# A change to a kernel

A Trainium2 kernel in Tile for eight cores. Each change is traced through the code before it is run; then its result is given, and at the end why.

## The inputs

From the reference program:

~~~python
kernel_name = 'mk_sandwich_d2_jaxref_r8_72d48a'
~~~

The reference program's inputs, by name, type and shape, before any split over the cores:

~~~text
L0_attn_x: bfloat16 [8, 512, 128]
L0_attn_ln1_w: bfloat16 [6, 128]
L0_attn_ln1_b: bfloat16 [6, 128]
L0_attn_wq: bfloat16 [6, 128, 128]
L0_attn_wk: bfloat16 [6, 128, 128]
L0_attn_wv: bfloat16 [6, 128, 128]
L0_attn_wo: bfloat16 [6, 128, 128]
L0_attn_bo: bfloat16 [6, 128]
L0_attn_ln2_w: bfloat16 [6, 128]
L0_attn_ln2_b: bfloat16 [6, 128]
L0_attn_w1: bfloat16 [6, 128, 512]
L0_attn_w2: bfloat16 [6, 512, 128]
L0_ffn_W_fc: bfloat16 [512, 128]
L0_ffn_W_proj: bfloat16 [128, 512]
L1_attn_Win: bfloat16 [128, 128]
L1_attn_bin_: bfloat16 [128]
L1_attn_A_log: bfloat16 [128, 64]
L1_attn_B: bfloat16 [128, 64]
L1_attn_C: bfloat16 [128, 64]
L1_attn_Dp: bfloat16 [128]
L1_attn_dt: bfloat16 [128]
L1_attn_Wout: bfloat16 [128, 128]
L1_attn_bout: bfloat16 [128]
L1_ffn_W_r: bfloat16 [128, 128]
L1_ffn_W_k: bfloat16 [128, 128]
L1_ffn_W_v: bfloat16 [128, 128]
L1_ffn_mu_r: bfloat16 [128]
L1_ffn_mu_k: bfloat16 [128]
~~~

## The kernel

This version passes the check below.

~~~python
import math
import numpy as np
import ml_dtypes
import concourse.bass as bass
import concourse.tile as tile
from concourse import mybir
F = mybir.ActivationFunctionType
A = mybir.AluOpType
AX = mybir.AxisListType
BF = mybir.dt.bfloat16
F32 = mybir.dt.float32
F32R = mybir.dt.float32r
DEPTH = 6
FILLS4 = (4, 2, 0, 4, 0)
FILLS0 = (6, 3, 4, 0, 12)
TF = (4, 3)
FILLS = (4, 2, 0, 4, 0)
NLIM, QLIM = 70.0, 12.0
GROUP = [list(range(8))]
SH = ("core_a", "core_b", "hbm")
def input_shard_spec():
    return {
        "L0_attn_x": (SH, None, None),
        "L1_attn_A_log": (SH, None),
        "L1_attn_B": (SH, None),
        "L1_attn_C": (SH, None),
        "L1_attn_Dp": (SH,),
        "L1_attn_dt": (SH,),
    }
def _spike_thresholds():
    def count(y):
        m, c = 0.0, 0
        for _ in range(5):
            m = 0.9 * m + y - (1.0 if m > 1.0 else 0.0)
            c += m > 1.0
        return c
    th = []
    for k in range(1, 6):
        lo, hi = 0.0, 4.0
        for _ in range(80):
            mid = 0.5 * (lo + hi)
            lo, hi = (lo, mid) if count(mid) >= k else (mid, hi)
        th.append(hi)
    return th
def _consts():
    bf = ml_dtypes.bfloat16
    eye = np.eye(128, dtype=np.float32)
    cen = eye - 1.0 / 128
    blk = np.kron(np.eye(8), np.ones((16, 16))).astype(np.float32)
    small = np.concatenate([eye, cen, blk, 0.5 * cen, np.kron(np.eye(8), np.ones((16, 1)))], axis=1).astype(bf)
    p = np.arange(128)
    f = np.arange(512)
    l = 4 * p[:, None] + np.arange(4)[None, :]
    th = 2 * np.pi * (f + 0.25) / 512
    ang = l[:, :, None] * th[None, None, :]
    fwd = np.stack([np.cos(ang), np.sin(ang)], axis=1).reshape(128, 2 * 4 * 512).astype(bf)
    fp = (np.arange(4)[None, :] * 128 + p[:, None])
    lc = 4 * (np.arange(512) % 128) + np.arange(512) // 128
    ang2 = (2 * np.pi * (fp + 0.25) / 512)[:, :, None] * lc[None, None, :]
    inv = (np.stack([np.cos(ang2), np.sin(ang2)], axis=1) / 512).reshape(128, 2 * 4 * 512).astype(bf)
    return small, fwd, inv
def kernel(tc, ins, outs):
    nc = tc.nc
    small_np, fwd_np, inv_np = _consts()
    small_d = nc.inline_tensor(small_np, name="c_small")
    fwd_d = nc.inline_tensor(fwd_np, name="c_fwd")
    inv_d = nc.inline_tensor(inv_np, name="c_inv")
    TH = _spike_thresholds()
    H2 = range(2)
    with (
        tc.sbuf_pool(name="cst", bufs=1) as cst,
        tc.sbuf_pool(name="wrk", bufs=2) as wrk,
        tc.psum_pool(name="ps", bufs=1) as ps,
        nc.allow_low_precision(reason="bf16 branches"),
        nc.allow_non_contiguous_dma("weights"),
    ):
        V, S, G, T = nc.vector, nc.scalar, nc.gpsimd, nc.tensor
        def mm(out, lhsT, rhs, start=True, stop=True, **k):
            return T.matmul(out, lhsT, rhs, start=start, stop=stop, skip_group_check=True, **k)
        def bank(name, dt=F32, w=512):
            return ps.tile([128, w], dt, name=name, tag="w", bufs=5)
        def bgbank(name, dt=F32, w=512):
            return ps.tile([128, w], dt, name=name, tag="bg", bufs=1)
        def flat(ap):
            return ap.rearrange("p a b -> p (a b)")
        S.preload_act_table_set("natural_log_exp_and_others")
        def D(out, in_):
            nc.sync.dma_start(out=out, in_=in_)
        def D3(out, in_):
            nc.gpsimd.dma_start(out=out, in_=in_)
        x0 = cst.tile([128, 4, 128], BF, name="x0")
        small = cst.tile([128, 520], BF, name="small")
        I, C, BLK, CH, HB = small[:, 0:128], small[:, 128:256], small[:, 256:384], small[:, 384:512], small[:, 512:520]
        rowsA = cst.tile([12, 128], BF, name="rowsA")
        rowsB = cst.tile([18, 128], BF, name="rowsB")
        rowsC = cst.tile([3, 128], BF, name="rowsC")
        wqkv = cst.tile([128, 6, 3, 128], BF, name="wqkv")
        wo2 = cst.tile([128, 6, 5, 128], BF, name="wo2")
        w1 = cst.tile([128, 6, 512], BF, name="w1")
        L = lambda n: ins["L0_attn_" + n]
        D(x0[:], ins["L0_attn_x"][0].rearrange("(p t) c -> p t c", t=4))
        D(small[:], small_d[:, :])
        D3(rowsA[0:6, :], L("ln1_w")[:, :])
        D3(rowsA[6:12, :], L("ln1_b")[:, :])
        for j, n in enumerate(("wq", "wk", "wv")):
            D(wqkv[:, 0, j, :], L(n)[0])
        D3(rowsB[0:6, :], L("ln2_w")[:, :])
        D3(rowsB[6:12, :], L("ln2_b")[:, :])
        D3(rowsB[12:18, :], L("bo")[:, :])
        D(w1[:, 0, :], L("w1")[0])
        D(wo2[:, 0, 0, :], L("wo")[0])
        D(wo2[:, 0, 1:5, :], L("w2")[0].rearrange("(b f) c -> f b c", b=4))
        for j, n in enumerate(("wq", "wk", "wv")):
            D(wqkv[:, 1:6, j, :], L(n)[1:6].rearrange("i p c -> p i c"))
        D(w1[:, 1:6, :], L("w1")[1:6].rearrange("i p c -> p i c"))
        D(wo2[:, 1:6, 0, :], L("wo")[1:6].rearrange("i p c -> p i c"))
        for i in range(1, DEPTH):
            D(wo2[:, i, 1:5, :], L("w2")[i].rearrange("(b f) c -> f b c", b=4))
        ssm = cst.tile([8, 3, 2, 64], BF, name="ssm")
        dtt = cst.tile([8, 2], BF, name="dtt")
        dpr = cst.tile([1, 16], BF, name="dpr")
        binr = cst.tile([1, 128], BF, name="binr")
        for k, n in enumerate(("A_log", "B", "C")):
            D3(ssm[:, k], ins["L1_attn_" + n].rearrange("(h d) n -> d h n", h=2))
        D3(dtt[:], ins["L1_attn_dt"][:].rearrange("(h d) -> d h", h=2))
        D(dpr[:], ins["L1_attn_Dp"][:].unsqueeze(0))
        D(binr[:], ins["L1_attn_bin_"][:].unsqueeze(0))
        for k, n in enumerate(("L1_attn_bout", "L1_ffn_mu_r", "L1_ffn_mu_k")):
            D(rowsC[k:k + 1, :], ins[n][:].unsqueeze(0))
        fcw = cst.tile([128, 4, 128], BF, name="fcw")
        D(fcw[:], ins["L0_ffn_W_fc"].rearrange("(b f) c -> f b c", b=4))
        pjw = cst.tile([128, 512], BF, name="pjw")
        D(pjw[:], ins["L0_ffn_W_proj"][:, :])
        sq5 = cst.tile([128, 5, 128], BF, name="sq5")
        for k, n in enumerate(("L1_attn_Win", "L1_attn_Wout", "L1_ffn_W_r", "L1_ffn_W_k", "L1_ffn_W_v")):
            D(sq5[:, k], ins[n][:, :])
        fwd = cst.tile([128, 2, 4, 512], BF, name="fwd")
        D(fwd[:].rearrange("p a b c -> p (a b c)"), fwd_d[:, :])
        inv = cst.tile([128, 2, 4, 512], BF, name="inv")
        D(inv[:].rearrange("p a b c -> p (a b c)"), inv_d[:, :])
        def const(name, v, dt=F32, w=1):
            t = cst.tile([128, w], dt, name=name)
            V.memset(t[:], v)
            return t
        oc = const("oc", 1.0 / 128, BF)
        o1 = const("o1", 1.0, BF, 128)
        nth = cst.tile([128, 5], F32, name="nth")
        for k in range(5):
            V.memset(nth[:, k:k + 1], -float(TH[k]))
        If = cst.tile([128, 128], F32, name="If")
        bqs = cst.tile([128, 6, 2], F32, name="bqs")
        bs = cst.tile([128, 4, 6], F32, name="bs")
        mv = cst.tile([128, 4, 2], F32, name="mv")
        lv0 = cst.tile([128, 4], F32, name="lv0")
        rs0 = cst.tile([128, 4], F32, name="rs0")
        h0 = cst.tile([128, 4, 128], F32R, name="h0")
        Ir = cst.tile([128, 128], F32R, name="Ir")
        Z = [ps.tile([128, 512], F32, name=f"Z{h}", tag="Z", bufs=2) for h in H2]
        def input_ln():
            for h in H2:
                sl = slice(2 * h, 2 * h + 2)
                for t in (2 * h, 2 * h + 1):
                    V.bn_stats(bs[:, t, :], x0[:, t, :])
                for t in (2 * h, 2 * h + 1):
                    V.bn_aggr(mv[:, t, :], bs[:, t, :])
                S.activation(lv0[:, sl], mv[:, sl, 1], F.Ln, bias=1e-5)
                S.activation(rs0[:, sl], lv0[:, sl], F.Exp, scale=-0.5)
            V.tensor_copy(Ir[:], I)
            for t in range(4):
                V.tensor_scalar(h0[:, t, :], x0[:, t, :], mv[:, t, 0:1], rs0[:, t:t + 1], op0=A.subtract, op1=A.mult)
        def enter():
            for h in H2:
                for t in range(2):
                    mm(Z[h][:, t * 128:t * 128 + 128], h0[:, 2 * h + t, :], Ir[:], start=t == 0)
        ZA = [z[:, 0:256] for z in Z]
        def columns(rows, n, name):
            v = cst.tile([128, n], F32, name=name)
            b = cst.tile([128, n], BF, name=name + "b")
            box = []
            def pe():
                box.append(bank(name + "_p", BF, 1024))
                T.transpose(box[0][:, 0:n], rows[:], I[0:n, 0:n])
            def dve():
                V.tensor_copy(v[:], box[0][:, 0:n])
                V.tensor_copy(b[:], box[0][:, 0:n])
            return v, b, pe, dve
        vA, vAb, vA_pe, vA_dve = columns(rowsA, 12, "vA")
        vB, vBb, vB_pe, vB_dve = columns(rowsB, 18, "vB")
        vC, vCb, vC_pe, vC_dve = columns(rowsC, 3, "vC")
        last = [None]
        def table(name):
            ld = S.preload_act_table_set(name)
            tc.add_manual_dep(ld.ins, last[0].ins.name, mybir.DependencyInfo(mybir.DependencyClass.NoSync, mybir.DependencyReason.DATA))
        def fill(n):
            if n:
                spare = bank("spare")
                for _ in range(n):
                    mm(spare[:, 0:128], I, C)
        def lns(srcs, cb=None, outs_=(None, None), fine=False, e=1e-5, slot=lambda n: None, fills=(0, 0), lead=0, mid=0, after=None):
            cp, sq, r, lv, rs, res = [], [], [], [], [], []
            for h in H2:
                sq.append(wrk.tile([128, 256], BF, name="sq", tag=f"sq{h}"))
                S.activation(sq[h][:], srcs[h], F.Square, bias=0.0 if cb is None else cb)
            slot("c")
            for h in H2:
                cp.append(wrk.tile([128, 256], F32 if fine else BF, name="cp", tag=f"cp{h}{fine}"))
                if cb is None:
                    V.tensor_copy(cp[h][:], srcs[h])
                else:
                    V.tensor_scalar(cp[h][:], srcs[h], cb, None, op0=A.add)
            for h in H2:
                r.append(bank("lnr"))
                for _ in range(0 if h else lead):
                    mm(r[0][:, 0:128], I, C)
                for t in range(2):
                    mm(r[h][:, 256 + t:257 + t], sq[h][:, t * 128:t * 128 + 128], oc[:])
                if h == 0:
                    slot("p")
                    slot("d")
                    fill(mid)
            if not slot("q"):
                fill(fills[0])
            for h in H2:
                lv.append(wrk.tile([128, 2], F32, name="lv", tag=f"lv{h}"))
                S.activation(lv[h][:], r[h][:, 256:258], F.Ln, bias=e)
                rs.append(wrk.tile([128, 2], F32R if fine else BF, name="rs", tag=f"rs{h}{fine}"))
                last[0] = S.activation(rs[h][:], lv[h][:], F.Exp, scale=-0.5)
            slot("a")
            for h in H2:
                for t in range(2):
                    mm(r[h][:, t * 128:t * 128 + 128], rs[h][:, t:t + 1].to_broadcast([128, 128]), Ir[:] if fine else I)
            if not slot("b") and not after:
                fill(fills[1])
            if after:
                after()
            for h in H2:
                o = outs_[h]
                if o is None:
                    o = wrk.tile([128, 256], F32R if fine else BF, name="xn", tag=f"xn{h}{fine}")[:]
                a, b = cp[h][:], r[h][:, 0:256]
                if len(o.shape) == 3:
                    a, b = (v.rearrange("p (a b) -> p a b", a=2) for v in (a, b))
                V.tensor_tensor(o, a, b, op=A.mult)
                res.append(o)
            return res
        P = [{} for _ in range(DEPTH)]
        def row_sums(i):
            P[i]["sm"] = wrk.tile([128, 5], F32, name="sm")
            V.tensor_reduce(P[i]["sm"][:], wo2[:, i], axis=AX.X, op=A.add)
        def prep_pool(i):
            if i:
                prep_wf(i)
                prep_w1(i)
            prep_wo(i)
            if not i:
                prep_w1(i)
        def prep_w1(i):
            w1f = P[i]["w1f"] = cst.tile([128, 512], BF, name=f"w1f{i}")
            G.tensor_scalar(w1f[:], w1[:, i], vB[:, i:i + 1], 0.99, op0=A.mult, op1=A.mult)
        def prep_wo(i):
            d = P[i]
            woc = cst.tile([128, 5, 128], BF, name=f"woc{i}")
            smm = wrk.tile([128, 5], F32, name="smm")
            if "sm" in d:
                G.tensor_scalar(smm[:], d.pop("sm")[:], 1.0 / 128, 1.0, op0=A.mult, op1=A.mult)
            else:
                tr = wrk.tile([128, 5, 128], F32, name="tr")
                src, k, at = wo2[:, i], 64, 0
                while k >= 1:
                    dst = tr[:, :, at:at + k]
                    G.tensor_tensor(dst, src[:, :, 0:k], src[:, :, k:2 * k], op=A.add)
                    src, at, k = dst, at + k, k // 2
                G.tensor_scalar(smm[:].unsqueeze(2), src, 1.0 / 128, 1.0, op0=A.mult, op1=A.mult)
            G.tensor_tensor(woc[:], wo2[:, i], smm[:].unsqueeze(2).to_broadcast([128, 5, 128]), op=A.subtract)
            d["woc"] = woc
        def prep_wf(i):
            wf = cst.tile([128, 3, 128], BF, name=f"wf{i}")
            (V if i == 0 else G).tensor_scalar(flat(wf[:]), flat(wqkv[:, i]), vA[:, i:i + 1], 1.0, op0=A.mult, op1=A.mult)
            P[i]["wf"] = wf
        def u1a(i):
            pb = P[i]["pb"] = bank("pq")
            for k, w in enumerate((0, 2)):
                mm(pb[:, k:k + 1], wqkv[:, i, w, :], vAb[:, 6 + i:7 + i], start=k == 0)
        def u1b(i):
            if "pb" not in P[i]:
                P[i]["pb"] = bank("pq")
            pb = P[i]["pb"]
            for b in range(4):
                mm(pb[:, 2 + b:3 + b], w1[:, i, b * 128:b * 128 + 128], vBb[:, 6 + i:7 + i], start=i == 0 and b == 0)
        def u1(i):
            u1a(i)
            u1b(i)
        def u2a(i):
            V.tensor_copy(bqs[:, i], P[i]["pb"][:, 0:2])
            if i == 0:
                P[i].pop("pb")
        def u2b(i):
            pb = P[i].pop("pb")
            b1 = cst.tile([128, 4], F32, name=f"b1{i}")
            V.tensor_scalar(b1[:], pb[:, 2:6], 0.99, None, op0=A.mult)
            bb = cst.tile([128, 5], BF, name=f"bb{i}")
            V.tensor_copy(bb[:, 0:1], bqs[:, i, 1:2])
            V.tensor_copy(bb[:, 1:5], pb[:, 2:6])
            P[i].update(b1=b1, bb=bb)
        def u2(i):
            u2a(i)
            u2b(i)
        def u3(i):
            pl, bb, woc = P["bg"], P[i]["bb"], P[i]["woc"]
            mm(pl[:, 256:257], woc[:, 0, :], bb[:, 0:1], start=False)
            mm(pl[:, 256:257], C, vBb[:, 12 + i:13 + i], start=False)
            for b in range(4):
                mm(pl[:, 257:258], woc[:, 1 + b, :], bb[:, 1 + b:2 + b], start=False)
        def u4(i):
            pl = P["bg"]
            P[i]["ca"] = cst.tile([128, 1], BF if i else F32, name=f"ca{i}")
            P[i]["cf"] = cst.tile([128, 1], BF, name=f"cf{i}")
            V.tensor_copy(P[i]["ca"][:], pl[:, 256:257])
        def u4b(i):
            pl, d = P["bg"], P[i]
            if i:
                V.tensor_scalar(d["cf"][:], pl[:, 257:258], 0.01, None, op0=A.mult)
            else:
                V.scalar_tensor_tensor(d["cf"][:], pl[:, 257:258], 0.01, d["ca"][:], op0=A.mult, op1=A.add)
        def shift(c):
            for h in H2:
                mm(ZA[h], I, c[:, 0:1].to_broadcast([128, 256]), start=False)
        def u5(i):
            pt = P[i]["pt"] = bgbank("pt", BF, 1024)
            for b in range(4):
                T.transpose(pt[:, b * 128:b * 128 + 128], w1[:, i, b * 128:b * 128 + 128], I)
        def u6(i):
            w1t = P[i]["w1t"] = cst.tile([128, 512], BF, name=f"w1t{i}")
            S.activation(w1t[:], P[i].pop("pt")[:, 0:512], F.Copy)
        def u7(i):
            for b in range(4):
                mm(P["bg"][:, 0:128], P[i]["w1t"][:, b * 128:b * 128 + 128], P[i]["woc"][:, 1 + b, :], start=b == 0)
        def u8(i):
            lin = P[i]["lin"] = cst.tile([128, 128], BF, name=f"lin{i}")
            V.tensor_scalar(lin[:], P["bg"][:, 0:128], vB[:, i:i + 1], 0.01, op0=A.mult, op1=A.mult)
        P = dict(enumerate(P))
        vs = [cst.tile([128, 2, 128], BF, name=f"vs{h}") for h in H2]
        plan = {}
        def layer(i, safe=False, fills=FILLS):
            def at(where):
                def go(eng=""):
                    fs = () if safe else plan.pop((i, where + eng), ())
                    for f in fs:
                        f()
                    return len(fs)
                return go
            d = P[i]
            wf = d["wf"]
            xs = lns(ZA, None, slot=at("ln1"), fills=fills, lead=2 if i else 0)
            if safe:
                km = wrk.tile([128, 3], F32, name="km")
                for h in H2:
                    kT = bank("kT")
                    mm(kT[:, 0:256], wf[:, 1, :], xs[h])
                    V.tensor_reduce(km[:, h:h + 1], kT[:, 0:256], axis=AX.X, op=A.max, negate=True)
                V.tensor_tensor(km[:, 2:3], km[:, 0:1], km[:, 1:2], op=A.min)
                dk = wrk.tile([128, 128], BF, name="dk")
                V.tensor_scalar(dk[:], I, km[:, 2:3], None, op0=A.mult)
                dq = wrk.tile([128, 128], BF, name="dq")
                V.tensor_scalar(dq[:], I, bqs[:, i, 0:1], None, op0=A.mult)
            kq, vp, ek, eq = [], [], [], []
            for h in H2:
                kq.append(bank("kq"))
                vp.append(bank("vp"))
                eq.append(wrk.tile([128, 256], BF, name="eq", tag=f"eq{h}"))
                ek.append(wrk.tile([128, 256], BF, name="ek", tag=f"ek{h}"))
                q, x = kq[h], xs[h]
                mm(q[:, 256:512], wf[:, 0, :], x)
                for t in range(2):
                    mm(q[:, t * 128:t * 128 + 128], x[:, t * 128:t * 128 + 128], wf[:, 1, :], start=False)
                    if safe:
                        mm(q[:, t * 128:t * 128 + 128], o1[:], dk[:], start=False)
                if safe:
                    qt = bank("qt")
                    for t in range(2):
                        mm(qt[:, t * 128:t * 128 + 128], x[:, t * 128:t * 128 + 128], wf[:, 0, :], start=t == 0)
                        mm(qt[:, t * 128:t * 128 + 128], o1[:], dq[:], start=False)
                    nm = wrk.tile([128, 16], F32, name="nm")
                    V.tensor_reduce(nm[:], qt[:, 0:256].rearrange("p (a b) -> p a b", b=16), axis=AX.X, op=A.max, negate=True)
                    nme = wrk.tile([128, 16, 16], BF, name="nme")
                    V.tensor_copy(nme[:], nm[:].unsqueeze(2).to_broadcast([128, 16, 16]))
                    for t in range(2):
                        mm(q[:, 256 + t * 128:384 + t * 128], flat(nme[:, 8 * t:8 * t + 8, :]), I, start=False)
                for t in range(2):
                    mm(vp[h][:, t * 128:t * 128 + 128], x[:, t * 128:t * 128 + 128], wf[:, 2, :], start=t == 0)
            at("mid")("d")
            for h in H2:
                S.activation(eq[h][:], kq[h][:, 256:512], F.Exp, bias=bqs[:, i, 0:1])
                V.tensor_copy(flat(vs[h][:]), vp[h][:, 0:256])
            for h in H2:
                S.activation(ek[h][:], kq[h][:, 0:256], F.Exp)
            def sums(h):
                for t in range(2):
                    mm(vp[h][:, 256 + 8 * t:264 + 8 * t], eq[h][:, t * 128:t * 128 + 128], HB, start=t == 0)
            def spread(h):
                for t in range(2):
                    mm(vp[h][:, t * 128:t * 128 + 128], flat(x_[h][:, 8 * t:8 * t + 8, :]), I, start=False)
            cx = bank("cx")
            def context(h):
                for t in range(2):
                    mm(cx[:, 0:128], vs[h][:, t, :], ek[h][:, t * 128:t * 128 + 128], start=h == 0 and t == 0)
                for t in range(2):
                    mm(cx[:, 128:129], ek[h][:, t * 128:t * 128 + 128], o1[:, 0:1], start=False)
            fill(fills[4])
            sums(0)
            at("mid")("p")
            sums(1)
            at("mid")("q")
            context(0)
            context(1)
            x_, r_ = [], []
            for h in H2:
                r_.append(wrk.tile([128, 16], F32, name="rq", tag=f"rq{h}"))
                V.reciprocal(r_[h][:], vp[h][:, 256:272])
            for h in H2:
                x_.append(wrk.tile([128, 16, 16], BF, name="rse", tag=f"rse{h}"))
            V.tensor_copy(x_[0][:], r_[0][:].unsqueeze(2).to_broadcast([128, 16, 16]))
            S.activation(x_[1][:], r_[1][:].unsqueeze(2).to_broadcast([128, 16, 16]), F.Copy)
            at("post")("d")
            cm = wrk.tile([128, 128], BF, name="cm")
            V.tensor_tensor(cm[:], cx[:, 0:128], BLK, op=A.mult)
            rk = wrk.tile([128, 1], F32, name="rk")
            V.reciprocal(rk[:], cx[:, 128:129])
            at("post")("e")
            spread(0)
            spread(1)
            fill(fills[2])
            mm(cx[:, 256:384], cm[:], d["woc"][:, 0, :], start=False)
            if not at("z")():
                fill(fills[3])
            if i:
                shift(d["ca"])
            M = wrk.tile([128, 128], BF, name="M")
            S.activation(M[:], cx[:, 256:384], F.Copy, scale=rk[:, 0:1])
            for h in H2:
                n_ = wrk.tile([128, 256], BF, name="qn", tag=f"qn{h}")
                V.tensor_tensor(n_[:], eq[h][:], vp[h][:, 0:256], op=A.mult)
                mm(ZA[h], M[:], n_[:], start=False)
            at("late")("d")
            xs = lns(ZA, None if i else d["ca"][:, 0:1], slot=at("ln2"), fills=fills, after=lambda: shift(d["cf"]), lead=6)
            hss = [[], []]
            def hidden(h, b):
                hp = bank("hp")
                mm(hp[:, 0:256], d["w1f"][:, b * 128:b * 128 + 128], xs[h])
                hs = wrk.tile([128, 256], BF, name="hs", tag=f"hs{h}", bufs=4)
                if b % 2:
                    V.tensor_scalar(hs[:], hp[:, 0:256], d["b1"][:, b:b + 1], 0.0, op0=A.add, op1=A.max)
                else:
                    S.activation(hs[:], hp[:, 0:256], F.Relu, bias=d["b1"][:, b:b + 1])
                hss[h].append(hs)
            def back(h, bs):
                for b in bs:
                    mm(ZA[h], d["woc"][:, 1 + b, :], hss[h][b][:], start=False)
            for b in range(4):
                hidden(0, b)
            hidden(1, 0)
            hidden(1, 1)
            hidden(1, 2)
            mm(ZA[0], d["lin"][:], xs[0], start=False)
            hidden(1, 3)
            back(0, range(4))
            mm(ZA[1], d["lin"][:], xs[1], start=False)
            back(1, range(4))
            at("end")("p")
            at("end")("e")
            at("end")("g")
            at("end")("d")
        R = {}
        def flip(src, n, name, dt=BF):
            def pe():
                p = R[name + "p"] = bank(name + "_p", BF, 1024)
                for k in range(n):
                    T.transpose(p[:, k * 128:k * 128 + 128], src(k), I)
            def act():
                o = R[name] = cst.tile([128, n * 128], dt, name=name)
                S.activation(o[:], R.pop(name + "p")[:, 0:n * 128], F.Copy)
            return pe, act
        def out_pe():
            p = R["po"] = bank("po")
            mm(p[:, 0:128], sq5[:, 1, :], C)
            mm(p[:, 128:129], C, vCb[:, 0:1], start=False)
            mm(p[:, 256:384], o1[0:1, :], binr[:], start=False)
        def out_act():
            p = R.pop("po")
            for name, sl, w, dt in (("woutT", slice(0, 128), 128, BF), ("boutc", slice(128, 129), 1, BF), ("binb", slice(256, 384), 128, BF)):
                R[name] = cst.tile([128, w], dt, name=name)
                S.activation(R[name][:], p[:, sl], F.Copy)
        def mix_pool():
            R["mixes"] = []
            for k, at in ((1, 1), (2, 2)):
                wt = R["s4"][:, at * 128:at * 128 + 128]
                a = cst.tile([128, 128], BF, name=f"mixa{k}")
                G.tensor_scalar(a[:], wt, vC[:, k:k + 1], 1.0, op0=A.mult, op1=A.mult)
                om = cst.tile([128, 1], F32, name=f"om{k}")
                G.tensor_scalar(om[:], vC[:, k:k + 1], -1.0, 1.0, op0=A.mult, op1=A.add)
                b = cst.tile([128, 128], BF, name=f"mixb{k}")
                G.tensor_scalar(b[:], wt, om[:, 0:1], 1.0, op0=A.mult, op1=A.mult)
                R["mixes"].append((a, b))
        def k0_pool():
            io = R["io"] = cst.tile([128, 128], F32, name="io")
            G.iota(io[:], [[4, 128]], base=0, channel_multiplier=0, allow_small_or_imprecise_dtypes=True)
            R["wq4"] = cst.tile([128, 8, 2, 4], F32R, name="wq4")
            G.tensor_scalar(R["wq4"][:].rearrange("p a b c -> p (a b c)"), io[:, 0:64], 0.0, 1.0, op0=A.mult, op1=A.mult)
            R["pwe"] = cst.tile([128, 8, 128], F32R, name="pwe")
        def k1_act():
            a1 = R["a1"] = cst.tile([8, 2, 64], F32, name="a1")
            S.activation(a1[:], ssm[:, 0], F.Exp, scale=-1.0)
            dtb = dtt[:].unsqueeze(2).to_broadcast([8, 2, 64])
            ld = R["ld"] = cst.tile([8, 2, 2, 64], F32, name="ld")
            cb = cst.tile([8, 2, 64], F32, name="cb")
            G.tensor_tensor(cb[:], ssm[:, 1], ssm[:, 2], op=A.mult)
            G.tensor_tensor(ld[:, 1], cb[:], dtb, op=A.mult)
            G.tensor_tensor(ld[:, 0], a1[:], dtb, op=A.mult)
        def k2_pe():
            p = R["ltp"] = bank("lt_p")
            for k in range(2):
                T.transpose(p[:, 8 * k:8 * k + 8], R["ld"][:, k].rearrange("d h n -> d (h n)"), If[0:8, 0:8])
            mm(p[:, 16:32], o1[0:1, :], dpr[:], start=False)
        def k3_dve():
            lt = R["lt"] = cst.tile([128, 32], F32, name="lt")
            p = R.pop("ltp")
            V.tensor_copy(lt[:], p[:, 0:32])
            R["lneg"] = cst.tile([128, 8], F32, name="lneg")
            V.tensor_scalar(R["lneg"][:], p[:, 0:8], -1.0, None, op0=A.mult)
        def k4_act(ks):
            def go():
                for k in ks:
                    S.activation(R["pwe"][:, k], R["io"][:], F.Exp, scale=R["lneg"][:, k:k + 1])
            return go
        def k5_act():
            eq4 = cst.tile([128, 4, 8], F32, name="eq4")
            for q in range(4):
                S.activation(eq4[:, q, :], R["lt"][:, 0:8], F.Exp, scale=-float(q))
            for hh in range(2):
                sl = slice(64 * hh, 64 * hh + 64)
                for q in range(4):
                    G.tensor_tensor(R["wq4"][sl, :, hh, q], eq4[sl, q, :], R["lt"][sl, 8:16], op=A.mult)
        kk = cst.tile([128, 4, 16], BF, name="kk")
        def k6_pe(dds):
            for dd in dds:
                mm(P["bg"][:, 384 + dd * 8:392 + dd * 8], R["pwe"][:, dd, :], R["wq4"][:, dd].rearrange("p a b -> p (a b)"), start=False)
        def k7_dve(d0):
            V.tensor_copy(kk[:].rearrange("p q (h d) -> p d h q", h=2)[:, d0:d0 + 4], P["bg"][:, 384 + 8 * d0:416 + 8 * d0].rearrange("p (d h q) -> p d h q", h=2, q=4))
        kmine = cst.tile([128, 128], BF, name="kmine")
        def k8_pe(cs):
            def go():
                p = R["kfp"] = bank("kf_p")
                for fb in range(4):
                    for q in range(4):
                        mm(p[:, fb * 16:fb * 16 + 16], fwd[:, cs, q, fb * 128:fb * 128 + 128], kk[:, q, :], start=q == 0)
            return go
        def k9_dve(cs):
            def go():
                p = R.pop("kfp")
                if cs:
                    V.tensor_copy(kmine[:, 64:128], p[:, 0:64])
                else:
                    dp = R["lt"][:, 16:32].unsqueeze(1).to_broadcast([128, 4, 16])
                    V.tensor_tensor(kmine[:, 0:64].rearrange("p (a b) -> p a b", a=4), p[:, 0:64].rearrange("p (a b) -> p a b", a=4), dp, op=A.add)
            return go
        kall = cst.tile([128, 8, 128], BF, name="kall")
        def kshare():
            with tc.collective(replica_groups=GROUP, shared_outs=[kall[:]], sems=1) as cc:
                (rk_,) = cc.sems
                n_ = cc.remote_dma_broadcast_einops(kall[:], kmine[:], remote_sem=rk_, repeat="R p f -> S p R f")
                cc.wait_inc(rk_, n_, acquire=[kall[:]])
        g4 = cst.tile([128, 4], F32, name="g4")
        gi = cst.tile([1, 1], mybir.dt.int32, name="gi")
        def g1_pool():
            R["sqw"] = cst.tile([128, 6, 256], BF, name="sqw")
            for i in range(DEPTH):
                w = flat(P[i]["wf"][:])[:, 0:256]
                G.tensor_tensor(R["sqw"][:, i], w, w, op=A.mult)
            gb = R["gb"] = cst.tile([128, 6], F32, name="gb")
            G.tensor_tensor(gb[:], bqs[:, :, 0], bqs[:, :, 0], op=A.mult)
            G.tensor_scalar(gb[:], gb[:], 1.0 / QLIM**2, 1.0, op0=A.mult, op1=A.mult)
        def g2_pe():
            p = R["gp"] = bank("gp")
            for i in range(DEPTH):
                for k in range(2):
                    mm(p[:, 2 * i + k:2 * i + k + 1], R["sqw"][:, i, k * 128:k * 128 + 128], o1[:, 0:1], start=i == 0 and k == 0)
        def g3_dve():
            V.tensor_reduce(g4[:, 0:1], R["gb"][:], axis=AX.X, op=A.max)
            V.tensor_reduce(g4[:, 1:2], R.pop("gp")[:, 0:12], axis=AX.X, op=A.max)
            V.scalar_tensor_tensor(g4[:, 3:4], g4[:, 1:2], 128.0 / NLIM**2, g4[:, 0:1], op0=A.mult, op1=A.max)
        def g4_pe():
            T.transpose(P["bg"][0:1, 384:512], g4[:, 3:4], If[:])
        def g5_dve():
            g1 = cst.tile([1, 1], F32, name="g1")
            V.tensor_reduce(g1[:], P["bg"][0:1, 384:512], axis=AX.X, op=A.max)
            V.tensor_scalar(gi[:], g1[:], 1.0, None, op0=A.is_gt)
        def branch_on():
            R["unsafe"] = nc.values_load(gi[0:1, 0:1], min_val=0, max_val=1)
        def bg():
            P["bg"] = bgbank("pl")
        def go(i, where, *fs):
            plan.setdefault((i, where), []).extend(fs)
        U = lambda f, i: (lambda: f(i))
        for j in range(DEPTH):
            if j + 1 < DEPTH:
                go(j, "ln1p" if j else "endp", U(u1, j + 1))
                go(*((j, "midd") if j else (1, "ln1c")), U(u2, j + 1))
                go(j, "endp", U(u5, j + 1))
            go(j, "ln1a", U(u6, j))
            go(j, "midp" if j else "z", bg, U(u7, j))
            go(j, "midq" if j else "z", U(u3, j))
            go(j, "postd" if j else "lated", U(u4, j))
            go(j, "poste" if j else "lated", U(u4b, j))
            go(j, "ln2d", U(u8, j))
        go(0, "ln1q", U(u1b, 0), U(u5, 0))
        go(0, "midd", U(row_sums, 0), U(prep_pool, 0), U(u2b, 0))
        go(0, "ln2d", U(prep_wf, 1), U(prep_w1, 1))
        go(0, "ende", U(row_sums, 1), U(prep_wo, 1))
        go(0, "endg", U(prep_pool, 2), U(prep_pool, 3), U(prep_pool, 4), U(prep_pool, 5))
        go(1, "midp", vC_pe)
        go(1, "ln2d", vC_dve)
        fl = [flip(lambda t: x0[:, t, :], 4, "x0T"), flip(lambda k: fcw[:, k, :], 4, "fcT", F32R),
              flip(lambda k: pjw[:, k * 128:k * 128 + 128], 4, "pjT", F32R), flip(lambda k: sq5[:, (0, 2, 3, 4)[k], :], 4, "s4")]
        for j, (pe, act) in enumerate(fl):
            go(j + 1, "ln2p", pe)
            go(j + 1, "ln2a", act)
        go(4, "ln2a", mix_pool)
        go(5, "ln2p", out_pe)
        go(5, "ln2a", out_act)
        go(0, "ln2a", k1_act)
        go(1, "ln1p", k2_pe)
        go(1, "midd", k3_dve)
        go(2, "ln1a", k4_act((0, 1)))
        go(2, "ln2a", k5_act)
        go(3, "ln1a", k4_act((2, 3)))
        go(4, "ln1a", k4_act((4, 5)))
        go(3, "ln2a", k4_act((6, 7)))
        go(3, "z", lambda: k6_pe((0, 1)))
        go(3, "ln2q", lambda: k6_pe((2, 3)))
        go(4, "z", lambda: k6_pe((4, 5)))
        go(4, "ln2q", lambda: k6_pe((6, 7)))
        go(3, "endd", lambda: k7_dve(0))
        go(4, "endd", lambda: k7_dve(4))
        go(5, "ln1q", k8_pe(0))
        go(5, "lated", k9_dve(0))
        go(4, "midd", g1_pool)
        go(4, "endp", g2_pe)
        go(5, "ln1d", g3_dve)
        go(5, "z", g4_pe, lambda: fill(2))
        go(5, "lated", g5_dve)
        go(5, "endp", branch_on)
        go(5, "ln2q", k8_pe(1))
        go(5, "endd", k9_dve(1), kshare)
        ENG = mybir.EngineType
        with tc.manual_schedule(engines={ENG.PE, ENG.Activation, ENG.DVE, ENG.Pool}):
            G.tensor_copy(If[:], I)
            k0_pool()
            ahead = bank("ahead")
            for _ in range(36):
                mm(ahead[:, 0:128], o1[:], o1[:])
            vA_pe()
            input_ln()
            vA_dve()
            enter()
            vB_pe()
            u1a(0)
            prep_wf(0)
            u2a(0)
            vB_dve()
            layer(0, fills=FILLS0)
            for i in range(1, DEPTH):
                layer(i, fills=FILLS4 if i == 4 else FILLS)
        assert not plan, plan
        kept = {(k, h): cst.tile([128, 256], F32R if k == 1 else BF, name=f"t{k}_{h}") for k in (1, 2, 3) for h in H2}
        mine = [cst.tile([128, 256], BF, name=f"mine{h}") for h in H2]
        def keep(k, h):
            return kept[k, h][:]
        KRR = cst.tile([128, 4, 2, 128], BF, name="KRR")
        KII = cst.tile([128, 4, 2, 128], BF, name="KII")
        def rest():
            with tc.manual_schedule(engines={ENG.PE, ENG.Activation, ENG.DVE, ENG.Pool}):
                tail()
        def tail():
            x0T, fcT, pjT, woutT, boutc, binb = (R[n] for n in ("x0T", "fcT", "pjT", "woutT", "boutc", "binb"))
            winT, wvT, mixes = R["s4"][:, 0:128], R["s4"][:, 384:512], R["mixes"]
            kv = kall[:].rearrange("p r (s d) -> p s r d", s=8)
            XA = [Z[h][:, 256:512] for h in H2]
            fo = bgbank("fo")
            def fold(h, tk, start=False, eye=I):
                for t in range(2):
                    dst = fo[:, (1 - h) * 256 + t * 128:(1 - h) * 256 + t * 128 + 128]
                    if tk is None:
                        mm(dst, I, x0[:, 2 * h + t, :], start=start and t == 0)
                    else:
                        mm(dst, tk[h][:, t * 128:t * 128 + 128], eye, start=False)
            def slots(**k):
                return lambda n: k[n]() if n in k else None
            def first(h):
                mm(XA[h], C, x0T[:, h * 256:h * 256 + 256], stop=False)
            t1 = lns(ZA, None, [keep(1, h) for h in H2], fine=True, fills=(TF[0], 1), mid=3, slot=slots(b=lambda: (first(0), first(1))))
            for h in H2:
                mm(XA[h], Ir[:], t1[h], start=False)
            h2s = [[], []]
            zs = lns(XA, fine=True, fills=TF, lead=4, mid=3)
            late = []
            for h in H2:
                for b in range(4):
                    hp = bank("hp2")
                    mm(hp[:, 0:256], fcT[:, b * 128:b * 128 + 128], zs[h])
                    h2 = wrk.tile([128, 256], F32R, name="h2", tag=f"h2{h}", bufs=4)
                    hr = wrk.tile([128, 256], F32, name="hr", tag="hr", bufs=6)
                    if (h, b) == (0, 0):
                        V.tensor_scalar(hr[:], hp[:, 0:256], 0.0, None, op0=A.max)
                    else:
                        S.activation(hr[:], hp[:, 0:256], F.Relu)
                    if (h, b) == (1, 2):
                        late.append((h2, hr))
                    else:
                        (G if (h, b) in ((0, 1), (1, 0)) else V).tensor_tensor(h2[:], hr[:], hr[:], op=A.mult)
                    h2s[h].append(h2)
            for h2, hr in late:
                S.activation(h2[:], hr[:], F.Square)
            for cs in H2:
                G.tensor_copy(KRR[:, :, cs, :].rearrange("p s (r d) -> p s r d", r=8), kv[:, 0:4])
                G.tensor_copy(KII[:, :, cs, :].rearrange("p s (r d) -> p s r d", r=8), kv[:, 4:8])
            yp = [bank("yp") for h in H2]
            cn = [bank("cnt") for h in H2]
            for h in H2:
                for n, b in enumerate(((0, 2, 1, 3), (1, 0, 2, 3))[h]):
                    mm(yp[h][:, 0:256], pjT[:, b * 128:b * 128 + 128], h2s[h][b][:], start=n == 0)
            for h in (1, 0):
                fold(h, None, h == 1)
                fold(h, t1, eye=Ir[:])
            seen = [0, 0]
            for h, k in ((0, 0), (0, 1), (1, 0), (0, 2), (1, 1), (0, 3), (1, 2), (0, 4), (1, 3), (1, 4)):
                sk = wrk.tile([128, 256], BF, name="sk", tag=f"sk{h}", bufs=5)
                sign = h == 1
                if sign:
                    S.activation(sk[:], yp[h][:, 0:256], F.Sign, bias=-float(TH[k]))
                else:
                    V.tensor_scalar(sk[:], yp[h][:, 0:256], float(TH[k]), None, op0=A.is_gt)
                mm(cn[h][:, 0:256], CH if sign else C, sk[:], start=seen[h] == 0, stop=seen[h] == 4)
                seen[h] += 1
            t2 = lns([c[:, 0:256] for c in cn], None, [keep(2, h) for h in H2], e=25e-5, fills=TF, lead=3, mid=3)
            for h in H2:
                mm(XA[h], I, t2[h], start=False)
            u = wrk.tile([128, 4, 128], BF, name="u")
            zs = lns(XA, fills=TF, lead=4, mid=3)
            for h in H2:
                up = bank("up")
                for t in range(2):
                    mm(up[:, t * 128:t * 128 + 128], zs[h][:, t * 128:t * 128 + 128], winT, start=t == 0)
                V.tensor_tensor(u[:, 2 * h:2 * h + 2], up[:, 0:256].rearrange("p (a b) -> p a b", a=2), binb[:].unsqueeze(1).to_broadcast([128, 2, 128]), op=A.add)
            ufs = [bank("uf") for g in H2]
            yts = [bank("yt") for h in H2]
            def forward(g, ts):
                for fb in range(2):
                    for cs in range(2):
                        at = (2 * fb + cs) * 128
                        f0 = (2 * g + fb) * 128
                        for t in ts:
                            mm(ufs[g][:, at:at + 128], fwd[:, cs, t, f0:f0 + 128], u[:, t, :], start=t == 0 and fb == 0 and cs == 0)
            def middle(g):
                p = ufs[g]
                us = wrk.tile([128, 2, 2, 128], BF, name="us")
                for a in range(2):
                    S.activation(flat(us[:, a]), p[:, a * 256:a * 256 + 256], F.Copy)
                parts = (slice(0, 1), slice(1, 2)) if g == 0 else (slice(0, 2),)
                pa = wrk.tile([128, 2, 2, 128], BF, name="pa")
                pb = wrk.tile([128, 2, 2, 128], BF, name="pb")
                for sl in parts:
                    fs = slice(2 * g + sl.start, 2 * g + sl.stop)
                    V.tensor_tensor(pa[:, sl], us[:, sl], KRR[:, fs], op=A.mult)
                    V.tensor_tensor(pb[:, sl], us[:, sl], KII[:, fs], op=A.mult)
                yr = wrk.tile([128, 2, 128], BF, name="yr")
                yi = wrk.tile([128, 2, 128], BF, name="yi")
                V.tensor_tensor(yr[:], pa[:, :, 0], pb[:, :, 1], op=A.subtract)
                V.tensor_tensor(yi[:], pa[:, :, 1], pb[:, :, 0], op=A.add)
                return yr, yi
            def inverse(g, ys_, hs_):
                for h in hs_:
                    for cs in H2:
                        for fb in range(2):
                            mm(yts[h][:, 0:256], ys_[cs][:, fb, :], inv[:, cs, 2 * g + fb, h * 256:h * 256 + 256], start=g == 0 and cs == 0 and fb == 0)
            forward(0, (0, 1))
            forward(0, (2, 3))
            forward(1, range(4))
            fold(1, t2)
            fold(0, t2)
            y0 = middle(0)
            y1 = middle(1)
            inverse(0, y0, H2)
            ops = []
            for h in H2:
                inverse(1, y1, [h])
                ys = wrk.tile([128, 256], BF, name="ys", tag=f"ys{h}")
                S.activation(ys[:], yts[h][:, 0:256], F.Copy)
                ops.append((bank("op"), ys))
            for o, ys in ops:
                mm(o[:, 0:256], I, boutc[:, 0:1].to_broadcast([128, 256]))
                mm(o[:, 0:256], woutT[:], ys[:], start=False)
            t3 = lns([o[:, 0:256] for o, _ in ops], None, [keep(3, h) for h in H2], fills=TF, lead=2, mid=3)
            for h in H2:
                mm(XA[h], I, t3[h], start=False)
            z3 = wrk.tile([128, 4, 130], BF, name="z3")
            V.memset(z3[:, 3, 0:2], 0.0)
            bsb = wrk.tile([128, 512], F32, name="bsb")
            lns(XA, None, [z3[:, 2 * h:2 * h + 2, 2:130] for h in H2], fills=(0, 2), lead=4, mid=3, slot=slots(q=lambda: fold(1, t3), b=lambda: fold(0, t3)))
            S.activation(bsb[:], fo[:], F.Copy)
            cur = lambda s: z3[:, s, 2:130]
            prv = lambda s: z3[:, s - 1, 2:130] if s else z3[:, 3, 1:129]
            (ra, rb), (ka, kb) = mixes
            w = lambda name, h, dt=F32: wrk.tile([128, 256], dt, name=name, tag=f"{name}{h}")
            k2, rg = {}, {}
            for h in (1, 0):
                rp, kp = bank("rp"), bank("kp")
                for s_ in (2 * h, 2 * h + 1):
                    dst = rp[:, s_ % 2 * 128:s_ % 2 * 128 + 128]
                    mm(dst, cur(s_), ra[:], start=s_ % 2 == 0)
                    mm(dst, prv(s_), rb[:], start=False)
                for s_ in (2 * h, 2 * h + 1):
                    dst = kp[:, s_ % 2 * 128:s_ % 2 * 128 + 128]
                    mm(dst, ka[:], cur(s_), start=s_ % 2 == 0)
                    mm(dst, kb[:], prv(s_), start=False)
                e = rg[h] = w("e", h)
                S.activation(e[:], rp[:, 0:256], F.Exp, scale=-1.0)
                V.tensor_scalar(e[:], e[:], 1e18, None, op0=A.min)
                kr = w("kr", h, BF)
                if h == 0:
                    S.activation(rg[1][:], rg[1][:], F.Ln, bias=1.0)
                    S.activation(rg[1][:], rg[1][:], F.Exp, scale=-1.0)
                S.activation(kr[:], kp[:, 0:256], F.Relu)
                k2[h] = w("k2", h, BF)
                if h:
                    V.tensor_tensor(k2[h][:], kr[:], kr[:], op=A.mult)
            S.activation(rg[0][:], rg[0][:], F.Ln, bias=1.0)
            S.activation(rg[0][:], rg[0][:], F.Exp, scale=-1.0)
            def product(h):
                vv = bank("vv")
                for t in range(2):
                    mm(vv[:, t * 128:t * 128 + 128], k2[h][:, t * 128:t * 128 + 128], wvT, start=t == 0)
                ov = wrk.tile([128, 2, 128], F32, name="ov", tag=f"ov{h}")
                if h:
                    V.tensor_tensor(flat(ov[:]), rg[h][:], vv[:, 0:256], op=A.mult)
                else:
                    vc = w("vc", h)
                    S.activation(vc[:], vv[:, 0:256], F.Copy)
                    G.tensor_tensor(flat(ov[:]), rg[h][:], vc[:], op=A.mult)
                return ov
            def stats(h, ov):
                b6 = wrk.tile([128, 2, 6], F32, name="b6", tag=f"b6{h}")
                m2 = wrk.tile([128, 2, 2], F32, name="m2", tag=f"m2{h}")
                for t in range(2):
                    V.bn_stats(b6[:, t, :], ov[:, t, :])
                for t in range(2):
                    V.bn_aggr(m2[:, t, :], b6[:, t, :])
                l_ = wrk.tile([128, 2], F32, name="l4", tag=f"l4{h}")
                S.activation(l_[:], m2[:, :, 1], F.Ln, bias=1e-5)
                r_ = wrk.tile([128, 2], F32, name="r4", tag=f"r4{h}")
                S.activation(r_[:], l_[:], F.Exp, scale=-0.5)
                return ov, m2, r_
            def finish(h, ov, m2, r_):
                ce = wrk.tile([128, 2, 128], F32, name="ce", tag=f"ce{h}")
                for t in range(2):
                    V.tensor_scalar(ce[:, t, :], ov[:, t, :], m2[:, t, 0:1], None, op0=A.subtract)
                at = (1 - h) * 256
                for t in range(2):
                    c = slice(t * 128, t * 128 + 128)
                    V.scalar_tensor_tensor(mine[h][:, c], ce[:, t, :], r_[:, t:t + 1], bsb[:, at + t * 128:at + t * 128 + 128], op0=A.mult, op1=A.add)
            o1_ = product(1)
            V.tensor_tensor(k2[0][:], kr[:], kr[:], op=A.mult)
            o0_ = product(0)
            finish(1, *stats(1, o1_))
            finish(0, *stats(0, o0_))
        with tc.If(R["unsafe"] < 1) as cmp:
            rest()
        with cmp.Else():
            enter()
            for i in range(DEPTH):
                layer(i, safe=True)
            rest()
        every = [cst.tile([128, 8, 256], BF, name=f"every{h}") for h in H2]
        with tc.collective(replica_groups=GROUP, shared_outs=[every[1][:], every[0][:]], sems=2) as cc:
            n_ = [cc.remote_dma_broadcast_einops(every[h][:], mine[h][:], remote_sem=cc.sems[h], repeat="R p f -> S p R f") for h in (1, 0)]
            for h in (1, 0):
                cc.wait_inc(cc.sems[h], n_[1 - h], acquire=[every[h][:]])
        for h in (1, 0):
            nc.sync.dma_start(out=outs[0].rearrange("b (p t) c -> p b t c", t=4)[:, :, 2 * h:2 * h + 2, :], in_=every[h][:].rearrange("p r (t c) -> p r t c", t=2))
~~~

## The check

Each version is built for the chip and then run in the instruction-level simulator with its race detector on. The run must end, and the outputs must be finite and agree with the reference within bounds. A version can fail by a data race, a semaphore race, a deadlock, NaN or inf, wrong values, a read of memory that it has not written, or a refusal by the build. The simulator fills memory that was never written with NaN and refuses most reads of bytes that still belong to an earlier tile. Tile gives a tile its slot at its first write; tiles of one tag take their slots in the order in which the code first writes them, while other ready work may be reordered; a deadlock over slots is found when the kernel is built.

## Change 1, to the kernel above

~~~diff
--- before.py
+++ after.py
@@ -351,7 +351,7 @@
                 return go
             d = P[i]
             wf = d["wf"]
-            xs = lns(ZA, None, slot=at("ln1"), fills=fills, lead=2 if i else 0)
+            xs = lns(ZA, None, slot=at("ln1"), fills=fills)
             if safe:
                 km = wrk.tile([128, 3], F32, name="km")
                 for h in H2:
@@ -544,8 +544,8 @@
         def k6_pe(dds):
             for dd in dds:
                 mm(P["bg"][:, 384 + dd * 8:392 + dd * 8], R["pwe"][:, dd, :], R["wq4"][:, dd].rearrange("p a b -> p (a b)"), start=False)
-        def k7_dve(d0):
-            V.tensor_copy(kk[:].rearrange("p q (h d) -> p d h q", h=2)[:, d0:d0 + 4], P["bg"][:, 384 + 8 * d0:416 + 8 * d0].rearrange("p (d h q) -> p d h q", h=2, q=4))
+        def k7_dve(d0, d1):
+            V.tensor_copy(kk[:].rearrange("p q (h d) -> p d h q", h=2)[:, d0:d1], P["bg"][:, 384 + 8 * d0:384 + 8 * d1].rearrange("p (d h q) -> p d h q", h=2, q=4))
         kmine = cst.tile([128, 128], BF, name="kmine")
         def k8_pe(cs):
             def go():
@@ -576,6 +576,7 @@
             for i in range(DEPTH):
                 w = flat(P[i]["wf"][:])[:, 0:256]
                 G.tensor_tensor(R["sqw"][:, i], w, w, op=A.mult)
+        def g1b_pool():
             gb = R["gb"] = cst.tile([128, 6], F32, name="gb")
             G.tensor_tensor(gb[:], bqs[:, :, 0], bqs[:, :, 0], op=A.mult)
             G.tensor_scalar(gb[:], gb[:], 1.0 / QLIM**2, 1.0, op0=A.mult, op1=A.mult)
@@ -605,7 +606,7 @@
             if j + 1 < DEPTH:
                 go(j, "ln1p" if j else "endp", U(u1, j + 1))
                 go(*((j, "midd") if j else (1, "ln1c")), U(u2, j + 1))
-                go(j, "endp", U(u5, j + 1))
+                go(j + 1, "ln1p", U(u5, j + 1))
             go(j, "ln1a", U(u6, j))
             go(j, "midp" if j else "z", bg, U(u7, j))
             go(j, "midq" if j else "z", U(u3, j))
@@ -635,17 +636,17 @@
         go(3, "ln1a", k4_act((2, 3)))
         go(4, "ln1a", k4_act((4, 5)))
         go(3, "ln2a", k4_act((6, 7)))
-        go(3, "z", lambda: k6_pe((0, 1)))
-        go(3, "ln2q", lambda: k6_pe((2, 3)))
-        go(4, "z", lambda: k6_pe((4, 5)))
-        go(4, "ln2q", lambda: k6_pe((6, 7)))
-        go(3, "endd", lambda: k7_dve(0))
-        go(4, "endd", lambda: k7_dve(4))
+        go(3, "ln2q", lambda: k6_pe((0, 1)))
+        go(4, "z", lambda: k6_pe((2, 3)))
+        go(4, "ln2q", lambda: k6_pe((4, 5, 6, 7)))
+        go(3, "endd", lambda: k7_dve(0, 2))
+        go(4, "endd", lambda: k7_dve(2, 8))
         go(5, "ln1q", k8_pe(0))
         go(5, "lated", k9_dve(0))
-        go(4, "midd", g1_pool)
-        go(4, "endp", g2_pe)
-        go(5, "ln1d", g3_dve)
+        go(3, "midd", g1_pool)
+        go(4, "midd", g1b_pool)
+        go(4, "ln1q", g2_pe)
+        go(4, "endd", g3_dve)
         go(5, "z", g4_pe, lambda: fill(2))
         go(5, "lated", g5_dve)
         go(5, "endp", branch_on)
@@ -791,13 +792,15 @@
             y1 = middle(1)
             inverse(0, y0, H2)
             ops = []
+            outs2 = [bank("op") for h in H2]
+            for o in outs2:
+                mm(o[:, 0:256], I, boutc[:, 0:1].to_broadcast([128, 256]))
             for h in H2:
                 inverse(1, y1, [h])
                 ys = wrk.tile([128, 256], BF, name="ys", tag=f"ys{h}")
                 S.activation(ys[:], yts[h][:, 0:256], F.Copy)
-                ops.append((bank("op"), ys))
+                ops.append((outs2[h], ys))
             for o, ys in ops:
-                mm(o[:, 0:256], I, boutc[:, 0:1].to_broadcast([128, 256]))
                 mm(o[:, 0:256], woutT[:], ys[:], start=False)
             t3 = lns([o[:, 0:256] for o, _ in ops], None, [keep(3, h) for h in H2], fills=TF, lead=2, mid=3)
             for h in H2:
~~~

### Trace

1. The hunks, in diff order.
- `layer`: the first `lns` call loses `lead=2 if i else 0`. Touches columns 0:128 of `lnr` 0 (tag "w", 5 banks).
- `k7_dve(d0, d1)`: a variable range of `kk` and of columns 384+8·d0 to 384+8·d1 of the "bg" bank (tag "bg", 1 bank).
- `g1_pool` is split: `sqw` stays, `gb` goes to `g1b_pool`.
- `u5(j + 1)` moves from (j, "endp") to (j+1, "ln1p"). Its `pt` uses the "bg" slot.
- `k6`, `g1`, `g2` and `g3` are re-placed; `k7` keeps its places with new ranges, and `g1b` takes (4, "midd"). `gp` is a "w" bank.
- Tail: both `op` banks are allocated and given the `boutc` matmul before `inverse(1, ...)`.

2. Lead removed. Does anything need those two matmuls? They wrote `r[0][:, 0:128]`, which nothing reads before `mm(r[h][:, t * 128:...], rs[h]..., ...)` overwrites it with the default start=True. `Ln` reads only columns 256:258, both written by the `sq` matmuls. The second of these has start=True and clears bits, not data, as the Trainium skill's PSUM page states, so column 256 survives. Closed.

3. `k7` ranges. The first call gives columns 384:400 and `kk` d 0:2; the second gives 400:448 and d 2:8. The rearranges give [128,2,2,4] and [128,6,2,4] on both sides, together covering d 0..7. The rank is that of a partition dimension plus three free ones, and only the d count differs from the earlier 4. DVE reads PSUM and writes SBUF, which is legal.

4. Does each `k7` read the bank that its `k6` wrote? `P["bg"]` is replaced at (j, "midp") for j≥1.
- Layer 3: a new bank at midp, `u7` with start at b=0, then `k6((0,1))` at ln2q writes 384:400, and `k7(0,2)` at endd reads it.
- Layer 4: a new bank, `k6((2,3))` at z writes 400:416, `k6((4,5,6,7))` at ln2q writes 416:448, and `k7(2,8)` reads 400:448.
No column is read from a bank in which it was not written.

5. Accumulation in that bank. `k6` uses start=False. `u7`'s first matmul clears the whole bank's bits, and each of these columns is written once after that, so it overwrites. No later start matmul hits the bank before `k7`: `u7` and `u3` are earlier in the layer. Closed.

6. Operands of `k6`. `pwe` 0,1 come at (2, ln1a), 2,3 at (3, ln1a), 6,7 at (3, ln2a), and 4,5 at (4, ln1a). `wq4` is filled at (2, ln2a). The uses at (3, ln2q), (4, z) and (4, ln2q) all come later. `k8_pe(0)` at (5, ln1q) reads `kk` after both `k7` calls. Closed.

7. `u5` at (j+1, "ln1p"). The loop appends `u5(j)` to (j, ln1p) during trip j-1, and `u1(j+1)` after it in trip j. Layer 1 therefore runs `u5(1)`, `u1(2)`, `k2_pe`; layer 5 runs `u5(5)` alone. `u6(j)` at ln1a follows in the same layer and finds `P[j]["pt"]`. Layer 0 keeps `u5(0)` at ln1q.
Can the single "bg" slot lock? `pt` waits for the last accessors of layer j-1's `pl`: `u8` at ln2d and `k7` at endd. Both are on DVE ahead of layer j's `cp` copies and need only earlier PE work. `pl` of layer j at midp then waits for `u6` on ACT, which needs `pt` and the `Ln`/`Exp` fed by `r` matmuls before midp on PE. No cycle.

8. `g1`/`g1b`. `g1_pool` at (3, midd) reads `wf` 0..5; the last come from `prep_pool(5)` at (0, endg). `g1b_pool` at (4, midd) reads `bqs[:, :, 0]`. The last column is written by `u2(5)`, which the loop put first in (4, midd). `sqw` is ready for `g2_pe` at (4, ln1q), and `gb` and `gp` for `g3_dve` at (4, endd). `g4_pe` at (5, z) reads `g4[:, 3:4]` later. Every name exists before its use.

9. Longest new hold: `gp` now occupies a "w" bank from (4, ln1q) to (4, endd). Suspicion: does layer 4 run out of five banks?
At ln1: `lnr` 0, `pq` from `u1(5)`, `lnr` 1 and `gp` make four. `kq` 0 is the fifth. `vp` 0 takes `lnr` 0's bank once the DVE product `xs` 0 is done; `kq` 1 takes `lnr` 1's after `xs` 1; `vp` 1 needs `pq`, which `u2(5)` frees. `u2(5)` is on DVE directly after `xs` 1 and needs only `pb`, so it does not wait for `vp` 1. The write comes earlier in the code than that release, but on another engine. Layer 1 has the same pressure: `pq` and `ltp` are both held until midd while four banks are wanted.

10. Next, `cx`. Live: `gp`, `kq` 0, `vp` 0, `kq` 1, `vp` 1. `cx` waits for `eq` 0 and `ek` 0 on ACT (or the pair of the other half), which need nothing from `cx`. If slots rotated strictly, `cx`, the fifth tile after `gp`, would want `gp`'s bank and lock. But `kf_p` in layer 5 is held from ln1q to `k9_dve(0)` at lated, past `cx`'s first write in the same pattern, in the version stated to pass; slots therefore come from whichever bank is free.

11. The rest of layer 4, where layer 5's first `kf_p` would already be gone. At ln2: `gp`, `lnr` 0, `s4p` (flip at ln2p), `lnr` 1 make four; `cx` is freed by `M`, and `vp` by the `n_` products, both issued before. z holds `k6`, so no spare bank is taken there. Then `s4p` frees at ln2a, the `lnr` banks at `xs`, and each `hp` at its relu, leaving at least two banks turning over. DVE reaches endd using only PE work already issued, and `g3_dve` frees `gp`. No deadlock.

12. Emptied or filled places. (3, z) is now empty, so `fill(4)` takes a spare bank beside `vp` 0, `vp` 1 and `cx`: it fits. (4, ln1q) is no longer empty, so its fill is skipped. Keys such as "midd", "ln1q" and "endd" are all popped, so `assert not plan` holds. (4, endp) and (5, ln1d) have no entries left. The safe path pops nothing.

13. Tail. The first writes run `uf` 0, `uf` 1, `yt` 0, `yt` 1 (in `inverse(0, ...)`), `op` 0, `op` 1. `op` 0 is fifth in that order, and `op` 1, the sixth, needs a freed `uf`. `middle(0)` and `middle(1)` copy both out on ACT ahead of this point, and those copies need no `op`. Then `mm(o, I, boutc...)` with start sets the bits of columns 0:256, and `woutT` with start=False adds to them. No other start hits either bank in between, because `inverse` writes the `yt` banks. `boutc` comes from `out_act` in layer 5. Afterwards `yt` 0 and 1 free through `ys`, leaving room for `lnr` and spares.

14. Shared-bank conflicts. `k6` at ln2q writes the bank that `u8` reads on DVE at ln2d; `u8` comes first in the code and Tile's same-bank tracking orders the pair. `k7` against `k6` is a plain read after write. No unordered pair appears.

15. Weighing. The riskiest new access is `gp` held across all of layer 4 with five "w" banks; it closes by `u2(5)` freeing `pq` right after `xs` 1 and by the ACT exponentials freeing `kq` 0 for `cx`. Operand order and column ranges agree throughout. The forecast is a pass, with slot pressure as the remaining doubt.

Verdict before the run: it passes the check (chance of passing: 90 in 100).

### Result

The version passed the check.

## Why change 1 passed

A near version read memory that it had not written, or went out of bounds:

~~~text
concourse.bass_interp.WorkerFailure: Worker process crashed during simulation: 1 (exit code 1), 2 (exit code 1), 3 (exit code 1), 4 (exit code 1), 5 (exit code 1), 6 (exit code 1), 7 (exit code 1), 8 (exit code 1)
Worker 1 raised RuntimeError: Attempt to read data for sbuf tensor bqs_173 (id: 27) accessed memory that's partially uninitialized
(The other workers' errors are in this exception's `raised`, and on stderr.)
~~~

From that version to this one:

~~~diff
--- before.py
+++ after.py
@@ -577,4 +577,5 @@
                 w = flat(P[i]["wf"][:])[:, 0:256]
                 G.tensor_tensor(R["sqw"][:, i], w, w, op=A.mult)
+        def g1b_pool():
             gb = R["gb"] = cst.tile([128, 6], F32, name="gb")
             G.tensor_tensor(gb[:], bqs[:, :, 0], bqs[:, :, 0], op=A.mult)
@@ -644,4 +645,5 @@
         go(5, "lated", k9_dve(0))
         go(3, "midd", g1_pool)
+        go(4, "midd", g1b_pool)
         go(4, "ln1q", g2_pe)
         go(4, "endd", g3_dve)
~~~

The easiest place to break is the early guard computation. `gb` squares `bqs[:, :, 0]`, one column for each of six layers, so every layer's `u2a` must have run first. Column 5 comes from `V.tensor_copy(bqs[:, i], P[i]["pb"][:, 0:2])` in `u2(5)`. The loop files that under (4, "midd"), and its `pb` is produced by `u1(5)` at (4, "ln1p").

The weight half needs only `P[i]["wf"]`, complete after `prep_pool(5)` at (0, "endg"), so `g1_pool` may move to (3, "midd"). The bias half may not. Hence `def g1b_pool():` and `go(4, "midd", g1b_pool)`: the loop's entry for `u2(5)` was appended to that list first, so the write precedes the read in the code and Tile orders Pool behind DVE.

The near version lacks exactly these two lines, so `gb` was computed at (3, "midd"). There `u2(4)` had filled column 4 and nothing had written column 5. The message names `bqs_173` as "partially uninitialized", which fits that single missing column; the column itself is inferred. The deciding rule, from the check and the message, is that every byte that a `tensor_tensor` reads must already be written. In the kernel before the change the whole of `g1_pool` stood at (4, "midd"), behind `u2(5)`.

On a chip. No chip run of this version is shown, and a pass in the simulator leaves that open.

The trace in hindsight. The forecast was right. Step 8 decided it: `sqw` needs only `wf`, while `gb` must follow `u2(5)`.

Step 9 is false in "`kq 0` is the fifth": "ln1b" is empty in layer 4, so `fill(fills[1])` writes a `spare` bank with 2 matmuls first. `spare` is the fifth and `kq` 0 the sixth; it can reuse that bank, since `spare` has no reader.

Step 10 is false in "the fifth tile after `gp`": `spare`, `kq` 0, `vp` 0, `kq` 1, `vp` 1 and `cx` follow, so `cx` is sixth and `vp` 1 fifth. Its conclusion stands.

The build and run settle the doubt over slots with `gp` held to (4, "endd").

To carry over. When a precomputation over all layers is moved a layer earlier, check for each operand which layer's slot writes its last column, and split off the part whose last column comes later, as `gb` was split from `sqw`.
